# A change to a kernel

A Trainium2 kernel in raw Bass. Each change is traced through the code before it is run; then its result is given, and at the end why.

## The inputs

From the reference program:

~~~python
kernel_name = 'mk_gps_d1_gnn_r32_a7fd4b'
~~~

The reference program's inputs, by name, type and shape:

~~~text
x: float32 [10000, 512]
src: int32 [10000]
dst: int32 [10000]
L0_gnn_label: int32 [1]
L0_gnn_W1_l: float32 [512, 512]
L0_gnn_W1_r: float32 [512, 512]
L0_gnn_b1: float32 [512]
L0_gnn_W2_l: float32 [512, 512]
L0_gnn_W2_r: float32 [512, 512]
L0_gnn_b2: float32 [512]
L0_mix_w_qkv: float32 [512, 1536]
L0_mix_proj_mat: float32 [8, 64, 64]
L0_mix_w_proj: float32 [512, 512]
L0_mix_b_proj: float32 [512]
L0_ffn_Wr: float32 [512, 8]
L0_ffn_br: float32 [8]
L0_ffn_W1: float32 [8, 512, 64]
L0_ffn_b1: float32 [8, 64]
L0_ffn_W2: float32 [8, 64, 512]
L0_ffn_b2: float32 [8, 512]
~~~

## The kernel

This version passes the check below. Parts that the changes do not touch are left out, as marked.

~~~python
from contextlib import ExitStack
import concourse.bass as bass
from concourse import mybir
P = 128
D = 512
KC = D // P
TG = 4
GROUP = TG * P
N = 10000
NG = 4 * -(-N // (4 * GROUP))
NP = NG * GROUP
NT = NG * TG
PAIRS = NG // 2
TRASH = NP - P
HEADS, HD = 8, 64
EXP, EH = 8, 64
SLOTS = 21
EDGE_FROM, EDGE_EXTRA = 8, 10
AW = 520
LOW = 32
STACK = LOW + EXP
EPS = 1e-5
ALU = mybir.AluOpType
ACT = mybir.ActivationFunctionType
F32 = mybir.dt.float32
F32R = mybir.dt.float32r
I32 = mybir.dt.int32
U32 = mybir.dt.uint32
def need(eng, sem, value):
    if not (isinstance(value, int) and value <= 0):
        eng.wait_ge(sem, value)
def active(t, lag, count):
    return not isinstance(t, int) or 0 <= t - lag < count
def turns(eng, body, tail, head=1, last=0, skip=0):
    for k in range(skip, 8 * head):
        body(k // 8, k % 8)
    with eng.Fori(head, PAIRS - last) as it:
        for k in range(8):
            body(it, k)
    for k in range(8 * last):
        body(PAIRS - last + k // 8, k % 8)
    for k in range(tail):
        body(PAIRS, k)
def group_turns(eng, body, tail, head=1, last=0):
    for b in range(2 * head):
        body(b // 2, b % 2)
    with eng.Fori(head, PAIRS - last) as it:
        for b in range(2):
            body(it, b)
    for b in range(2 * last):
        body(PAIRS - last + b // 2, b % 2)
    for b in range(tail):
        body(PAIRS + b // 2, b % 2)
def quad_turns(eng, body, tail, last=0):
    for k in range(4):
        body(0, k)
    with eng.Fori(1, NG // 4 - last) as it:
        for k in range(4):
            body(it, k)
    for k in range(4 * last):
        body(NG // 4 - last + k // 4, k % 4)
    for k in range(tail):
        body(NG // 4, k)
def lagged(turn, k, lag, per=8):
    return turn + (k - lag) // per, (k - lag) % per
def build(nc, x, src, dst, w1lT, w1rT, b1, w2lT, w2rT, b2, wqT, wkT, wv, pmat, wproj, bproj,
          wr, br, f1, fb1, f2, fb2, ident_in, tri_in, bmask_in, hmask_in, trash_in, expand_in,
          iota_in, out):
    with ExitStack() as ctx:
        def sb(name, shape, dt=F32):
            return ctx.enter_context(nc.sbuf_tensor(name, shape, dt))
        def sem(name):
            return ctx.enter_context(nc.semaphore(name))
        def split_d(name, shape):
            return [nc.dram_tensor(f"{name}_{n}_d", shape, F32) for n in ("high", "low")]
        hT_d = split_d("hT", [NG, P, KC * GROUP])
        w1l_d, w2r_d, f1_d, f2_d = (split_d(w, [P, KC * D]) for w in ("w1l", "w2r", "f1", "f2"))
        q_d = nc.dram_tensor("q_d", [NG, P, KC * GROUP], F32)
        r_d = nc.dram_tensor("r_d", [NG, P, KC * GROUP], F32)
        agg1_d = nc.dram_tensor("agg1_d", [NP, AW], F32)
        agg2_d = nc.dram_tensor("agg2_d", [NP, D], F32)
        y_d = nc.dram_tensor("y_d", [NP, D], F32)
        part_d = nc.dram_tensor("part_d", [NG, P, TG * D], F32)
        agg1_g = agg1_d.ap().rearrange("(g p j) w -> g p (j w)", p=P, j=TG)
        agg2_g = agg2_d.ap().rearrange("(g p j) w -> g p (j w)", p=P, j=TG)
        y_g = y_d.ap().rearrange("(g p j) w -> g p (j w)", p=P, j=TG)
        x_g = x.rearrange("(g p j) w -> g p (j w)", p=P, j=TG)
# ... lines 88 to 91 left out
        bank = [ctx.enter_context(nc.psum_tensor(f"bank{i}", [P, D], F32)) for i in range(8)]
# ... lines 93 to 102 left out
        KS = sb("KS", [P, KC, STACK])
# ... lines 104 to 107 left out
        def at(name, first, count=1, dt=F32, shape=None):
            return nc.alloc_sbuf_tensor_at(name, shape or [P, count, TG, D], dt,
                                           offset=base + int(first * TG * D * 4))
        def halves(name, first, count=1):
            return [at(f"{name}_high", first, count, F32R), at(f"{name}_low", first + count, count, F32R)]
# ... lines 113 to 117 left out
        E = at("head_expand", 9.5, dt=F32R, shape=[P, KC, P])
# ... lines 119 to 142 left out
        def router(name, place, cols, dt=F32):
            return nc.alloc_sbuf_tensor_at(name, [P, TG, cols], dt,
                                           offset=base + (19 * TG * D + 2 * D + 128 + place * TG * EXP) * 4)
# ... lines 146 to 155 left out
        G = sb("G", [P, 4, D])
        G_low = nc.alloc_sbuf_tensor_at("G_low", [P, 4, D], F32R, offset=nc.sbuf_base - 4 * D * 4)
        S = sb("S", [P, 4, P], F32R)
# ... lines 159 to 162 left out
        O = sb("O", [P, 4, AW])
# ... lines 164 to 173 left out
        def pair(name):
            return [sem(f"{name}{b}") for b in range(2)]
# ... lines 176 to 230 left out
        def prepared(eng):
            eng.drain().then_inc(s_prep, 1)
            eng.wait_ge(s_prep, 5)
        def need_apart(eng, sem, value):
            need(eng, sem, value)
            if not isinstance(value, int):
                eng.sem_inc(s_past[eng.engine], 1)
        def flat(buf, b=0):
            return buf[:, b].rearrange("p c n -> p (c n)").bitcast(F32)
        def chunks(psum):
            return psum[:, :].rearrange("p (c n) -> p c n", c=KC)
        def low_half(eng, out_, full, high):
            return eng.tensor_tensor(out_, full, high.bitcast(F32), ALU.subtract)
        def kpn(w):
            return w.rearrange("(c p) n -> p c n", p=P)
        LAG = ({"gather": 2, "stats": 4, "norm": 5, "build": 5, "high": 5, "sum": 6, "scatter": 7},
               {"gather": 0, "build": 2, "high": 2, "sum": 3, "scatter": 4})
        mix_edges, done = [], 0
        for t in range(32):
            now = 0 if t < EDGE_FROM else 1 + (t % 2 if EDGE_EXTRA <= t < 32 else 0)
            mix_edges.append([(s // 8, s % 8) for s in range(done, done + now)])
            done += now
        ahead = done - 32
        def edge_steps(turn, k):
            t = 8 * turn + k
            if isinstance(t, int) and t < 32:
                return mix_edges[t]
            return [lagged(turn, k, -ahead)] if active(t, -ahead, NT + 5) else []
        def item(ph, turn, k, what):
            lag = LAG[ph][what]
            t = 8 * turn + k
            if not active(t, lag, NT):
                return None
            turn_l, kk = lagged(turn, k, lag)
            return t - lag, turn_l, kk // 4, kk % 4
        def edge_load(sp, ph, turn, b):
            g = 2 * turn + b
            need(sp, e_s, ph * NT + 4 * g - 4)
            need(sp, e_gl, ph * NT + 4 * g - 4)
            for to, of in ((esrc[:, b, :], src_g[g]), (edst[:, b, :], dst_g[g]),
                           (erow[:, b, :], dst_row[g].to_broadcast([P, GROUP]))):
                sp.dma_start(to, of).then_inc(e_in[b], 16)
        def gather(pool, ph, i, turn, b, j, table):
            if j == 0:
                need_apart(pool, e_in[b], 48 * (ph * PAIRS + turn + 1))
            need_apart(pool, e_mm, ph * NT + i - 3)
            pool.indirect_dma_start(G[:, j, :], None, table,
                                    bass.IndirectOffsetOnAxis(ap=esrc[:, b, j:j + 1], axis=0)
                                    ).then_inc(e_g[j], 16)
        def edge_gather(pool, ph, turn, k, table, skip=0):
            it = item(ph, turn, k, "gather")
            if it and not (isinstance(it[0], int) and it[0] < skip):
                gather(pool, ph, *it, table)
        def edge_scatter(pool, ph, turn, k, agg, width):
            it = item(ph, turn, k, "scatter")
            if it:
                i, _, _, j = it
                if ph == 0 and isinstance(i, int) and i == 0:
                    pool.wait_ge(s_z1, 16 * NG)
                need_apart(pool, e_o, ph * NT + i + 1)
                need_apart(pool, e_sc, 16 * (ph * NT + i))
                pool.indirect_dma_start(agg, bass.IndirectOffsetOnAxis(ap=eidx[:, j, 0:1], axis=0),
                                        O[:, j, 0:width], None, compute_op=ALU.add).then_inc(e_sc, 16)
# ... lines 294 to 319 left out
        def edge_pe(pe, ph, turn, k, psum):
            it = item(ph, turn, k, "sum")
            if it:
                i, _, _, j = it
                pe.wait_ge(e_s, ph * NT + i + 1)
                need(pe, e_o, ph * NT + i)
                pe.wait_ge(e_gl, ph * NT + i + 1)
                pe.matmul(psum, S[:, j, :], G_high[:, j % 2, :], start=True, stop=False)
                pe.matmul(psum, S[:, j, :], G_low[:, j, :], start=False, stop=True).then_inc(e_mm, 1)
        def edge_out(act, ph, turn, k, psum):
            it = item(ph, turn, k, "sum")
            if it:
                i, _, _, j = it
                act.wait_ge(e_mm, ph * NT + i + 1)
                need(act, e_sc, 16 * (ph * NT + i - 3))
                act.copy(O[:, j, 0:D], psum).then_inc(e_o, 1)
        def edge_high(act, ph, turn, k):
            it = item(ph, turn, k, "high")
            if it:
                i, turn1, b, j = it
                if ph == 0:
                    act.wait_ge(e_n, i + 1)
                else:
                    act.wait_ge(e_g[j], 16 * (NT // 4 + 2 * turn1 + b + 1))
                need(act, e_mm, ph * NT + i - 1)
                act.copy(G_high[:, j % 2, :], G[:, j, :]).then_inc(e_gh, 1)
        def edge_low(pool, ph, turn, k):
            it = item(ph, turn, k, "high")
            if it:
                i, _, _, j = it
                pool.wait_ge(e_gh, ph * NT + i + 1)
                low_half(pool, G_low[:, j, :], G[:, j, :], G_high[:, j % 2, :]).then_inc(e_gl, 1)
# ... lines 352 to 363 left out
        def _(sp):
# ... lines 365 to 386 left out
            def nodes(turn, k):
# ... lines 388 to 416 left out
                if isinstance(t, int) and t == NT - 2:
                    sp.wait_ge(a_tr, NT - TG)
                    sp.wait_ge(a_xl, NT - TG)
                    sp.dma_start(wps[:, 0], kpn(wproj)).then_inc(s_fw, 16)
            turns(sp, nodes, 7, head=5, last=1)
            sp.wait_ge(a_rp, NT)
            sp.wait_ge(s_kept, 32 * 4)
# ... lines 424 to 429 left out
            def hid_in(turn, b):
                g = 2 * turn + b
                sp.dma_start(flat(rin, b), r_d[g]).then_inc(b_rin[b], 16)
                sp.dma_start(bagg[:, b].rearrange("p j w -> p (j w)"), agg1_g[g]).then_inc(b_agg[b], 16)
# ... lines 434 to 438 left out
            def hidden(turn, b):
# ... lines 440 to 462 left out
                if isinstance(g, int) and g == 3:
                    sp.dma_start(flat(phq[0]), q_d[0]).then_inc(m_ph[0], 16)
            group_turns(sp, hidden, 1, head=2, last=1)
            for b in range(2):
                sp.wait_ge(b_yst[b], 16 * PAIRS)
# ... lines 468 to 473 left out
            sp.dma_start(craw[0:EXP, 2, :], expand_in.rearrange("e c p -> e (c p)")).then_inc(s_craw, 16)
            def mix(turn, k):
                b, j = k // 4, k % 4
                g = 2 * turn + b
                first = isinstance(g, int)
                if active(g, 1, NG) and j == 0 and not (first and g < 3):
                    turn1, b1_ = lagged(turn, b, 1, 2)
                    sp.wait_ge(m_p, 4 * (g - 2))
                    for n in range(2):
                        sp.dma_start(flat(mhT[n], b1_), hT_d[n][g - 1]).then_inc(m_ht[b1_], 16)
                if j == 1:
                    if active(g, 3, NG):
                        sp.wait_ge(m_po, 4 * (g - 2))
                        sp.dma_start(part_d[g - 3], flat(mx_, 1 - b)).then_inc(m_st[1 - b], 16)
                    if active(g, 1, NG) and not (first and g < 3):
                        turn1, b1_ = lagged(turn, b, 1, 2)
                        sp.wait_ge(m_st[b1_], 16 * turn1)
                        sp.dma_start(flat(mx_, b1_), x_g[g - 1]).then_inc(m_x[b1_], 16)
                if active(g, -1, NG) and j == 2 and not (first and g < 1):
                    turn1, b1_ = lagged(turn, b, -1, 2)
                    sp.wait_ge(m_qz, 4 * g)
                    sp.dma_start(flat(phq[b1_]), q_d[2 * turn1 + b1_]).then_inc(m_ph[b1_], 16)
                for turn_e, ke in edge_steps(turn, k):
                    if ke % 4 == 2:
                        turn1, b1_ = lagged(turn_e, ke // 4, -1, 2)
                        g1 = 2 * turn1 + b1_
                        if active(g1, 0, NG) and not (isinstance(g1, int) and g1 < 2):
                            edge_load(sp, 1, turn1, b1_)
                if first and g == 5 and j == 3:
                    sp.wait_ge(s_csp, 5)
                    for n in range(2):
                        sp.dma_start(flat(F1[n]), f1_d[n][:]).then_inc(s_f, 16)
            turns(sp, mix, 5, head=4, last=1)
            sp.wait_ge(m_p, NT - TG)
            sp.wait_ge(e_sc, 16 * 2 * NT)
            sp.dma_start(flat(fa[0]), agg2_g[0]).then_inc(f_a[0], 16)
            sp.wait_ge(m_qz, NT)
            sp.dma_start(flat(fx[0]), part_d[0]).then_inc(f_p[0], 16)
            mix(PAIRS, 5)
            sp.wait_ge(m_p, NT)
            sp.dma_start(flat(fa[1]), agg2_g[1]).then_inc(f_a[1], 16)
            mix(PAIRS + 1, 1)
            sp.wait_ge(m_st[0], 16 * PAIRS)
            sp.dma_start(flat(fx[1]), part_d[1]).then_inc(f_p[1], 16)
# ... lines 518 to 520 left out
            def ffn(turn, k):
                g, b = 4 * turn + k, k % 2
                if active(g, 0, NG) and not (isinstance(g, int) and g < 2):
                    need(sp, f_st[k], 16 * turn)
                    sp.dma_start(flat(fx[k]), part_d[g]).then_inc(f_p[k], 16)
                    need(sp, f_tr, 4 * (g - 1))
                    sp.dma_start(flat(fa[b]), agg2_g[g]).then_inc(f_a[b], 16)
                if active(g, 2, NG):
                    sp.wait_ge(f_out, 4 * (g - 1))
                    sp.dma_start(out_g[g - 2], flat(fx[(k - 2) % 4])).then_inc(f_st[(k - 2) % 4], 16)
            quad_turns(sp, ffn, 2)
            for k in range(4):
                sp.wait_ge(f_st[k], 16 * NG // 4)
        @block.gpsimd
        def _(pool):
            pool.memset(zs[:, :].bitcast(F32), 0.0)
            pool.memset(E[:, :, :].bitcast(F32), 0.0)
            pool.memset(zero[:, :], 0.0).then_inc(s_zero, 1)
            pool.memset(O[:, :, :], 0.0)
            pool.memset(nhalf[:, :], -0.5)
            pool.memset(mv[:, :, :], 1.0)
            pool.memset(ones[:, :], 1.0)
            pool.memset(acc[:, :], 0.0)
            for j in range(TG):
                gather(pool, 0, j, 0, 0, j, x)
            prepared(pool)
            def split(i, q):
                high, lo = (h[:, 0, q, :] for h in splits[i][1])
                pool.wait_ge(s_hi, 4 * i + q + 1)
                low_half(pool, lo, raw[:, 0, q, :], high).then_inc(s_split, 1)
            def nodes(turn, k):
                t = 8 * turn + k
                slot = 2 * (k % 2)
                if active(t, 0, NT + 4):
                    need_apart(pool, a_s2, t + 1)
                    pool.tensor_scalar(veps[:, slot:slot + 2], mv[:, slot:slot + 2, 1], EPS, None, ALU.add
                                       ).then_inc(a_ve, 1)
                    pool.wait_ge(a_ve, t + 1)
                    pool.tensor_tensor(rs[:, slot:slot + 2], veps[:, slot:slot + 2], nhalf[:, slot:slot + 2],
                                       ALU.pow).then_inc(a_s3, 1)
                edge_scatter(pool, 0, turn, k, agg1_d.ap(), AW)
                if active(t, 2, NT):
                    turn2, k2 = lagged(turn, k, 2)
                    pool.wait_ge(a_xh, t - 1)
                    need(pool, a_T, t - 5)
                    low_half(pool, axr[1][:, 0, k2 % 4, :], ax[:, k2 // 4, k2 % 4, :], axr[0][:, 0, k2 % 4, :]
                             ).then_inc(a_xl, 1)
                if active(t, 4, NT):
                    rows = 128 if not (isinstance(t, int) and t - 4 >= NT - TG) else (N - (NP - GROUP)) // TG
                    pool.wait_ge(a_phi, t - 3)
                    need(pool, a_ks, t - 4)
                    pool.tensor_tensor(acc[0:rows, :], acc[0:rows, :], low[0:rows, k % 4, :], ALU.add
                                       ).then_inc(a_ks, 1)
                edge_low(pool, 0, turn, k)
                edge_gather(pool, 0, turn, k, x, skip=TG)
                if isinstance(t, int) and t in quarter:
                    split(*quarter[t])
            turns(pool, nodes, 7, head=5)
            pool.wait_ge(e_sc, 16 * NT)
            for b in range(2):
                pool.wait_ge(b_yst[b], 16 * PAIRS)
            pool.wait_ge(s_z2, 16 * NG)
            def mix(turn, k):
                t = 8 * turn + k
                for te in edge_steps(turn, k):
                    edge_low(pool, 1, *te)
                    edge_gather(pool, 1, *te, y_d.ap())
                    edge_scatter(pool, 1, *te, agg2_d.ap(), D)
                if isinstance(t, int) and t == 10:
                    pool.tensor_scalar(expand[:, :, :].rearrange("p c n -> p (c n)"),
                                       trash[:, 0:1].to_broadcast([P, D]), 0.0, None, ALU.mult)
                    pool.tensor_scalar(fb2s[:, :], trash[:, 0:1].to_broadcast([P, D]), 0.0, None,
                                       ALU.mult).then_inc(s_zf, 1)
                    pool.memset(lgT[:, :], 0.0).then_inc(s_zf, 1)
                    for b in range(2):
                        pool.tensor_scalar(maskT[:, b, :], trash[:, 0:1].to_broadcast([P, GROUP]), 0.0, None,
                                           ALU.mult).then_inc(s_zf, 1)
            turns(pool, mix, 5, head=4, last=1)
            pool.wait_ge(e_sc, 16 * 2 * NT)
            def ffn(turn, b):
                for j in range(TG):
                    t = 4 * (2 * turn + b) + j
                    need_apart(pool, f_s2, t + 1)
                    pool.tensor_scalar(veps[:, j:j + 1], mv[:, j, 1:2], EPS, None, ALU.add
                                       ).then_inc(f_ve, 1)
                    pool.wait_ge(f_ve, t + 1)
                    pool.tensor_tensor(rs[:, j:j + 1], veps[:, j:j + 1], nhalf[:, j:j + 1], ALU.pow
                                       ).then_inc(f_s3, 1)
            group_turns(pool, ffn, 0)
        @block.scalar
        def _(act):
            for i in range(2 * KC):
                act.wait_ge(k_pe, i + 1)
                act.copy((Wk if i < KC else Wq)[0][:, 0, i % KC, :], bank[i][:, :]).then_inc(k_hi, 1)
            act.wait_ge(s_w, 16 * (len(consts) + 2))
            act.wait_ge(s_zero, 1)
            for o in (0, LOW):
                act.copy(E[o:o + HEADS, :, :].rearrange("e c p -> e (c p)"), low[o:o + HEADS, 0, :])
            prepared(act)
            def nodes(turn, k):
                t, b, j = 8 * turn + k, k // 4, k % 4
                if active(t, 4, NT):
                    act.wait_ge(a_phi, t - 3)
                    need(act, a_T, t - 5)
                    act.copy(aph[0][:, k % 2, :], low[:, k % 4, :]).then_inc(a_ph, 1)
                if active(t, 2, NT):
                    turn2, k2 = lagged(turn, k, 2)
                    act.wait_ge(a_xn, t - 1)
                    need(act, a_T, t - 5)
                    act.copy(axr[0][:, 0, k2 % 4, :], ax[:, k2 // 4, k2 % 4, :]).then_inc(a_xh, 1)
                if active(t, 6, NT):
                    turn6, k6 = lagged(turn, k, 6)
                    qr = qbuf[:, 0, k6 % 4, :]
                    act.wait_ge(a_qp, t - 5)
                    need(act, a_qr[k6 % 4], 32 * (2 * turn6 + k6 // 4))
                    act.activation(qr, bank[6][:, :], ACT.Relu, scale=-1.0).then_inc(a_qmin, 1)
                    act.wait_ge(a_qmin, t - 5)
                    act.activation(qr, qr, ACT.Exp, scale=-1.0).then_inc(a_qexp, 1)
                edge_out(act, 0, turn, k, bank[5][:, :])
                edge_high(act, 0, turn, k)
                if active(t, 3, NT):
                    lo = low[:, (k - 3) % 4, :]
                    act.wait_ge(a_kp, t - 2)
                    need(act, a_pl, t - 6)
                    need(act, a_ks, t - 6)
                    act.activation(lo, bank[7][:, :], ACT.Relu, scale=-1.0).then_inc(a_min, 1)
                    act.wait_ge(a_min, t - 2)
                    act.activation(lo, lo, ACT.Exp, scale=-1.0).then_inc(a_exp, 1)
                if active(t, 2, NT):
                    turn2, k2 = lagged(turn, k, 2)
                    b2_, j2 = k2 // 4, k2 % 4
                    act.wait_ge(a_tr, t - 1)
                    if j2 == 0:
                        g2 = 2 * turn2 + b2_
                        need(act, a_qp, 4 * (g2 - 1))
                        need(act, a_rp, 4 * (g2 - 1))
                        need(act, a_kp, 4 * (g2 - 1))
                    act.copy(xT[0][:, b2_, :, j2 * P:(j2 + 1) * P], chunks(bank[5])).then_inc(a_ev, 1)
                if active(t, 6, NT):
                    turn6, k6 = lagged(turn, k, 6)
                    act.wait_ge(a_rp, t - 5)
                    need(act, a_qr[k6 % 4], 32 * (2 * turn6 + k6 // 4))
                    act.copy(rbuf[:, 0, k6 % 4, :], bank[4][:, :]).then_inc(a_re, 1)
                if isinstance(t, int) and t in quarter:
                    i, q = quarter[t]
                    if q == 0:
                        act.wait_ge(s_raw, 16 * (i + 1))
# ... lines 668 to 670 left out
                    act.copy(splits[i][1][0][:, 0, q, :], raw[:, 0, q, :]).then_inc(s_hi, 1)
            turns(act, nodes, 7, head=5)
            act.wait_ge(a_T, NT)
            for i in range(KC // 2, KC):
# ... lines 675 to 678 left out
                    act.wait_ge(c_mb, 1)
                act.copy(M[0][:, 0, c, :], m0 if c == 0 else bank[c][:, :]).then_inc(c_mh, 1)
            act.wait_ge(s_late, 16 * len(late))
            act.wait_ge(s_z2, 16 * NG)
            for j in range(4):
                act.wait_ge(a_qr[j], 32 * NG)
            act.wait_ge(c_ml, KC)
            def y_out(turn, b, j):
                act.wait_ge(b_y, 4 * (2 * turn + b) + j + 1)
                act.copy(by[:, b, j, :], bank[4 + j % 2][:, :]).then_inc(b_yo, 1)
            def hidden(turn, b):
                g = 2 * turn + b
                if active(g, 0, NG):
                    for j in range(TG):
                        act.wait_ge(b_tr, 4 * g + j + 1)
                        if j == 0:
                            need(act, b_h, 4 * g)
                        act.copy(baT[0][:, 0, :, j * P:(j + 1) * P], chunks(bank[means[j]])).then_inc(b_ev, 1)
                if active(g, 1, NG):
                    turn1, b1_ = lagged(turn, b, 1, 2)
                    need(act, b_yst[b1_], 16 * turn1)
                    for j in range(TG):
                        y_out(turn1, b1_, j)
                if active(g, 0, NG):
                    for o in range(KC):
                        act.wait_ge(b_hs, 4 * g + o + 1)
                        act.activation(low[:, o, :], low[:, o, :], ACT.Tanh, bias=b1c[:, o:o + 1]
                                       ).then_inc(b_th, 1)
                        if o == 0:
                            need(act, b_y, 4 * g)
                            need(act, b_hst, 32 * g)
                        act.wait_ge(b_th, 4 * g + o + 1)
                        act.copy(bhT[0][:, 0, o, :], low[:, o, :]).then_inc(b_hh, 1)
            group_turns(act, hidden, 0, head=2)
            act.wait_ge(b_hl, NT)
            def mix(turn, k):
                t = 8 * turn + k
                edges = edge_steps(turn, k)
                for te in edges[0:1]:
                    edge_high(act, 1, *te)
                if active(t, 1, NT) and k % 4 == 1:
                    g = 2 * turn + k // 4
                    act.wait_ge(m_z, g + 1)
                    need(act, m_zb, 4 * g)
                    act.copy(zs[0:STACK, :], pd[0:STACK, :]).then_inc(m_zh, 1)
                if active(t, 3, NT):
                    turn3, kk = lagged(turn, k, 3)
                    act.wait_ge(m_qz, t - 2)
                    need(act, m_p, 4 * (2 * turn3 + kk // 4 - 1))
                    act.copy(mqz[0][:, kk // 4, kk % 4, :], low[:, kk % 4, :]).then_inc(m_qh, 1)
                for te in edges[0:1]:
                    edge_out(act, 1, *te, bank[7][:, :])
                for te in edges[1:]:
                    edge_high(act, 1, *te)
                    edge_out(act, 1, *te, bank[7][:, :])
                if isinstance(t, int) and t == 16:
                    act.wait_ge(s_zf, 1)
                    act.wait_ge(s_craw, 64)
                    raw_wr = craw[:, 0, 0:KC * EXP].rearrange("p (c e) -> p c e", c=KC)
                    act.copy(wrs[:, :, 0, :], raw_wr).then_inc(s_csp, 1)
                    act.copy(fb2s[LOW:STACK, :], craw[LOW:STACK, 1, :])
                    act.copy(fb2s[0:EXP, :], craw[0:EXP, 1, :]).then_inc(s_csp, 1)
                    act.copy(expand[0:EXP, :, :].rearrange("e c p -> e (c p)"), craw[0:EXP, 2, :]
                             ).then_inc(s_csp, 1)
            act.wait_ge(b_yst[1], 16 * (PAIRS - 1))
            for j, steps in enumerate(((0, 1), (2, 3), (4,), ())):
                y_out(PAIRS - 1, 1, j)
                for k in steps:
                    mix(0, k)
            turns(act, mix, 5, head=4, last=1, skip=5)
            act.wait_ge(s_zf, 4)
            def ffn(turn, k):
                g, b = 4 * turn + k, k % 2
                if active(g, 1, NG):
                    for c in range(KC):
                        act.wait_ge(f_h1, 4 * (g - 1) + c + 1)
                        need(act, f_hl, 4 * (g - 2) + c + 1)
                        act.activation(frelu[:, 0, c, :], bank[2 + c % 2][:, :], ACT.Relu,
                                       bias=fb1c[:, c:c + 1]).then_inc(f_re, 1)
                        act.wait_ge(f_hm, 4 * (g - 1) + c + 1)
                        if c == 0:
                            need(act, f_h2, 4 * (g - 1))
                        act.copy(fhm[0][:, 0, c, :], frelu[:, 0, c, :]).then_inc(f_hh, 1)
                if active(g, 0, NG):
                    for j in range(TG):
                        act.wait_ge(f_tr, 4 * g + j + 1)
                        if j == 0:
                            need(act, f_h1, 4 * (g - 1))
                        act.copy(fxT[0][:, b, :, j * P:(j + 1) * P], chunks(bank[turned[j]])).then_inc(f_ev, 1)
                    act.wait_ge(f_r, g + 1)
                    need(act, f_lt, g)
                    act.activation(lgT[0:2 * EXP, :], bank[5][0:2 * EXP, :], ACT.Identity, bias=brc[:, 0:1]
                                   ).then_inc(f_l, 1)
                    act.wait_ge(f_d, g + 1)
                    act.activation(tope[:, :, 0], topd[:, :, 0], ACT.Exp).then_inc(f_e, 1)
                    act.wait_ge(f_mt, g + 1)
                    act.copy(maskT[0:STACK, b, :], bank[5][0:STACK, :]).then_inc(f_mtc, 1)
            quad_turns(act, ffn, 1)
        @block.vector
        def _(dve):
            dve.memset(blockP[:, :, :], 0.0).then_inc(s_z, 1)
            for i in range(2 * KC):
                dve.wait_ge(k_hi, i + 1)
                w = Wk if i < KC else Wq
                low_half(dve, w[1][:, 0, i % KC, :], bank[i][:, :], w[0][:, 0, i % KC, :]).then_inc(k_lo, 1)
            dve.wait_ge(s_w, 16 * (len(consts) + 2))
            dve.tensor_tensor(bias[:, :], bias[:, :], low[:, 1, :], ALU.add)
            prepared(dve)
            def nodes(turn, k):
                t, b, j = 8 * turn + k, k // 4, k % 4
                slot = 2 * (k % 2)
                edge = item(0, turn, k, "stats")
                if active(t, 0, NT + 4):
                    need(dve, a_s2, t)
                if active(t, 0, NT):
                    if j == 0:
                        dve.wait_ge(a_x[b], 16 * (turn + 1))
                    dve.bn_stats(st[:, :], ax[:, b, j, :]).then_inc(a_s1, 1)
                if edge:
                    i, turn4, b4, j4 = edge
                    dve.wait_ge(e_g[j4], 16 * (2 * turn4 + b4 + 1))
                    dve.bn_stats(est[:, :], G[:, j4, :]).then_inc(e_st, 1)
                need(dve, a_s3, t - 1)
                if active(t, 0, NT):
                    need_apart(dve, a_s1, t + 1)
                    last = dve.bn_aggr(mv[:, slot, :], st[:, :])
                if edge:
                    need_apart(dve, e_st, t - 3)
                    last = dve.bn_aggr(mv[:, slot + 1, :], est[:, :])
                if active(t, 0, NT + 4):
                    last.then_inc(a_s2, 1)
                if active(t, 4, NT):
                    dve.wait_ge(a_ph, t - 3)
                    need(dve, a_T, t - 5)
                    low_half(dve, aph[1][:, k % 2, :], low[:, k % 4, :], aph[0][:, k % 2, :]).then_inc(a_pl, 1)
                edge_build(dve, 0, turn, k)
                if active(t, 1, NT):
                    turn1, k1 = lagged(turn, k, 1)
                    xr = ax[:, k1 // 4, k1 % 4, :]
# ... lines 818 to 836 left out
                if active(t, 2, NT):
# ... lines 838 to 840 left out
                    low_half(dve, xT[1][:, k2 // 4, :, cols], chunks(bank[5]), xT[0][:, k2 // 4, :, cols]
                             ).then_inc(a_tl, 1)
            turns(dve, nodes, 6, head=5)
            dve.wait_ge(a_T, NT)
            for i in range(KC // 2):
# ... lines 846 to 865 left out
            def mean(turn, b):
                g = 2 * turn + b
                agg = bagg[:, b]
                dve.wait_ge(b_agg[b], 16 * (turn + 1))
                dve.tensor_scalar(rd[:, b, :], agg[:, :, D], 1.0, None, ALU.max).then_inc(b_d, 1)
                dve.wait_ge(b_d, 2 * g + 1)
                dve.reciprocal(rd[:, b, :], rd[:, b, :]).then_inc(b_d, 1)
                dve.wait_ge(b_d, 2 * g + 2)
                dve.tensor_copy(rdeg[:, bass.ds(4 * g, TG)], rd[:, b, :])
                for j in range(TG):
                    dve.tensor_scalar(agg[:, j, 0:D], agg[:, j, 0:D], rd[:, b, j:j + 1], None,
                                      ALU.mult).then_inc(b_ag, 1)
            def hidden(turn, b):
                g = 2 * turn + b
                if isinstance(g, int) and g == 0:
                    mean(0, 0)
                for j in range(TG):
                    dve.wait_ge(b_ev, 4 * g + j + 1)
                    cols = slice(j * P, (j + 1) * P)
                    low_half(dve, baT[1][:, 0, :, cols], chunks(bank[means[j]]), baT[0][:, 0, :, cols]
                             ).then_inc(b_al, 1)
                if active(g, -1, NG):
                    mean(*lagged(turn, b, -1, 2))
                def low_of(o):
                    dve.wait_ge(b_hh, 4 * g + o + 1)
                    low_half(dve, bhT[1][:, 0, o, :], low[:, o, :], bhT[0][:, 0, o, :]).then_inc(b_hl, 1)
                for o in range(KC):
                    if o == 0:
                        dve.wait_ge(b_rin[b], 16 * (turn + 1))
                    dve.wait_ge(b_h, 4 * g + o + 1)
                    dve.tensor_tensor(low[:, o, :], bank[2 + o % 2][:, :], rin[:, b, o, :], ALU.add
                                      ).then_inc(b_hs, 1)
                    if o >= 1:
                        low_of(o - 1)
                low_of(KC - 1)
            group_turns(dve, hidden, 0, head=2, last=1)
            def mix(turn, k):
                t = 8 * turn + k
                if active(t, 3, NT):
                    turn3, kk = lagged(turn, k, 3)
                    dve.wait_ge(m_zb, t - 2)
                    dve.tensor_tensor(low[:, kk % 4, :], phq[kk // 4][:, 0, kk % 4, :], bank[kk % 2][:, :],
                                      ALU.mult).then_inc(m_qz, 1)
                for te in edge_steps(turn, k):
                    edge_build(dve, 1, *te)
                if active(t, 9, NT):
                    turn9, kk = lagged(turn, k, 9)
                    xr = mx_[:, kk // 4, kk % 4, :]
                    if kk % 4 == 0:
                        dve.wait_ge(m_x[kk // 4], 16 * (turn9 + 1))
                    dve.wait_ge(m_p, t - 8)
                    dve.tensor_tensor(xr, bank[4 + kk % 2][:, :], xr, ALU.add).then_inc(m_po, 1)
                if active(t, 4, NT):
                    turn4, kk = lagged(turn, k, 4)
                    dve.wait_ge(m_qh, t - 3)
                    low_half(dve, mqz[1][:, kk // 4, kk % 4, :], low[:, kk % 4, :],
                             mqz[0][:, kk // 4, kk % 4, :]).then_inc(m_ql, 1)
                if active(t, 0, NT) and k % 4 == 0:
                    g = 2 * turn + k // 4
                    dve.wait_ge(m_den, g + 1)
                    need(dve, m_zl, g)
                    dve.reciprocal(pd[0:STACK, :], bank[2][0:STACK, :]).then_inc(m_z, 1)
                if active(t, 1, NT) and k % 4 == 1:
                    g = 2 * turn + k // 4
                    dve.wait_ge(m_zh, g + 1)
                    low_half(dve, zs[LOW:STACK, :], pd[LOW:STACK, :], zs[LOW:STACK, :]).then_inc(m_zl, 1)
                if isinstance(t, int) and t == 17:
                    dve.wait_ge(s_csp, 3)
                    low_half(dve, wrs[:, :, 1, :], craw[:, 0, 0:KC * EXP].rearrange("p (c e) -> p c e", c=KC),
                             wrs[:, :, 0, :]).then_inc(s_csp, 1)
                    high = fb2s[LOW:STACK, :]
                    low_half(dve, high, craw[LOW:STACK, 1, :], high).then_inc(s_csp, 1)
            turns(dve, mix, 9, head=4, last=1)
            def pre(turn, k, j):
                g, b = 4 * turn + k, k % 2
                if not active(g, 0, NG):
                    return
                x2, xn = fx[k][:, 0, j, :], fa[b][:, 0, j, :]
                t = 4 * g + j
                if j == 0:
                    dve.wait_ge(f_p[k], 16 * (turn + 1))
                    dve.wait_ge(f_a[b], 16 * (2 * turn + k // 2 + 1))
                    dve.tensor_copy(rd[:, b, :], rdeg[:, bass.ds(4 * g, TG)]).then_inc(f_rd, 1)
                    dve.wait_ge(f_rd, g + 1)
                dve.scalar_tensor_tensor(x2, xn, rd[:, b, j:j + 1], x2, ALU.mult, ALU.add
                                         ).then_inc(f_x2, 1)
                dve.wait_ge(f_x2, t + 1)
                dve.bn_stats(st[:, :], x2).then_inc(f_s1, 1)
                need_apart(dve, f_s1, t + 1)
                dve.bn_aggr(mv[:, j, :], st[:, :]).then_inc(f_s2, 1)
            def norm(turn, k, j):
                g = 4 * turn + k
                if active(g, 0, NG):
                    dve.wait_ge(f_s3, 4 * g + j + 1)
                    dve.tensor_scalar(fa[k % 2][:, 0, j, :], fx[k][:, 0, j, :], mv[:, j, 0:1],
                                      rs[:, j:j + 1], ALU.subtract, ALU.mult).then_inc(f_xn, 1)
            for j in range(TG):
                pre(0, 0, j)
            for j in range(TG):
                norm(0, 0, j)
            def ffn(turn, k):
                g, b, k1 = 4 * turn + k, k % 2, (k - 1) % 4
                def out_tile(j):
                    dve.wait_ge(f_h2, 4 * (g - 1) + j + 1)
                    x2 = fx[k1][:, 0, j, :]
                    dve.tensor_tensor(x2, bank[6 + j % 2][:, :], x2, ALU.add).then_inc(f_out, 1)
                for c in range(KC):
                    if active(g, 1, NG):
                        dve.wait_ge(f_re, 4 * (g - 1) + c + 1)
                        dve.wait_ge(f_m, 4 * (g - 1) + c + 1)
                        hm = frelu[:, 0, c, :]
                        dve.tensor_tensor(hm, hm, bank[4][:, :], ALU.mult).then_inc(f_hm, 1)
                        dve.wait_ge(f_hh, 4 * (g - 1) + c + 1)
                        low_half(dve, fhm[1][:, 0, c, :], frelu[:, 0, c, :], fhm[0][:, 0, c, :]
                                 ).then_inc(f_hl, 1)
                if active(g, 0, NG):
                    for j in range(TG):
                        cols = slice(j * P, (j + 1) * P)
                        dve.wait_ge(f_ev, 4 * g + j + 1)
                        low_half(dve, fxT[1][:, b, :, cols],
                                 bank[turned[j]][:, :].rearrange("p (c n) -> p c n", c=KC),
                                 fxT[0][:, b, :, cols]).then_inc(f_tl, 1)
                nxt = turn + (k + 1) // 4, (k + 1) % 4
                if active(g, 1, NG):
                    out_tile(0)
                pre(*nxt, 0)
                pre(*nxt, 1)
                if active(g, 1, NG):
                    out_tile(1)
                if active(g, 0, NG):
                    dve.wait_ge(f_lt, g + 1)
                    dve.tensor_copy(lg2[:, :, :], bank[4][:, :].rearrange("p (j e) -> p j e", j=TG)[:, :, 0:2 * EXP]
                                    ).then_inc(f_ch, 1)
                    dve.wait_ge(f_ch, 7 * g + 1)
                    dve.tensor_tensor(lg[:, :, :], lg2[:, :, 0:EXP], lg2[:, :, EXP:], ALU.add
                                      ).then_inc(f_ch, 1)
                    need_apart(dve, f_ch, 7 * g + 2)
                    for j in range(TG):
                        ins = dve.max(mx[:, j, :], lg[:, j, :])
                    ins.then_inc(f_ch, 1)
                    dve.wait_ge(f_ch, 7 * g + 3)
                    dve.tensor_tensor(topd[:, :, 0], mx[:, :, 0], mx[:, :, 0], ALU.subtract).then_inc(f_d, 1)
# ... lines 1008 to 1033 left out
        def _(pe):
# ... lines 1035 to 1044 left out
            THREE = ((0, 0), (0, 1), (1, 0))
            def product(out_, lhs, rhs, start=True, stop=True, fourth=None):
                for c in range(KC):
                    if c == KC - 1 and fourth:
                        pe.wait_ge(*fourth)
                    for i, (l, r) in enumerate(THREE):
                        last = pe.matmul(out_, lhs(l, c), rhs(r, c), start=start and c == 0 and i == 0,
                                         stop=stop and c == KC - 1 and i == 2)
                return last
            def turn_tile(psum, row):
                for c in range(KC):
                    last = pe.transpose(psum[:, c * P:(c + 1) * P], row[:, c * P:(c + 1) * P], ident[:, :])
                return last
            def nodes(turn, k):
# ... lines 1059 to 1090 left out
                if active(t, 5, NT):
# ... lines 1092 to 1101 left out
                    last.then_inc(a_T, 1)
            turns(pe, nodes, 6, head=5)
            pe.wait_ge(a_ks, NT)
            pe.wait_ge(a_re, NT)
# ... lines 1106 to 1127 left out
            def y_product(g, j):
                need(pe, b_yo, 4 * (g - 1) + j - 1)
                product(bank[4 + j % 2][:, :], lambda n, c: bhT[n][:, 0, c, j * P:(j + 1) * P],
                        lambda n, c: W2l[n][:, 0, c, :], fourth=(b_hl, 4 * g) if j == 0 else None
                        ).then_inc(b_y, 1)
            def hidden(turn, b):
# ... lines 1134 to 1140 left out
                    pe.wait_ge(b_hl, 4 * g - 1)
                    for j in range(TG):
                        y_product(g, j)
                if active(g, 0, NG):
                    if isinstance(g, int) and g == 0:
                        pe.wait_ge(s_w1l, 32)
                    for o in range(KC):
                        need(pe, b_hs, 4 * g + o - 1)
                        if o == 0:
                            pe.wait_ge(b_al, 4 * (g + 1))
                        product(bank[2 + o % 2][:, :], lambda n, c: W1l[n][:, 0, c, o * P:(o + 1) * P],
                                lambda n, c: baT[n][:, 0, c, :]).then_inc(b_h, 1)
            group_turns(pe, hidden, 0, head=2)
            def denominators(turn, b):
                g = 2 * turn + b
                pe.wait_ge(m_ph[b], 16 * (turn + 1))
                need(pe, m_z, g)
                for c in range(KC):
                    last = pe.matmul(bank[2][0:STACK, :], KS[:, c, :], phq[b][:, 0, c, :],
                                     start=c == 0, stop=c == KC - 1)
                last.then_inc(m_den, 1)
            def spread(turn, k):
                t = 8 * turn + k
                if active(t, 2, NT):
                    turn2, k2 = lagged(turn, k, 2)
                    if k2 % 4 == 0:
                        pe.wait_ge(m_zl, 2 * turn2 + k2 // 4 + 1)
                    need(pe, m_qz, t - 3)
                    pe.matmul(bank[k2 % 2][:, :], E[:, k2 % 4, :], zs[:, :], start=True, stop=True
                              ).then_inc(m_zb, 1)
            pe.wait_ge(b_hs, NT - 1)
            denominators(0, 0)
            pe.wait_ge(b_hl, NT - 1)
            y_product(NG, 0)
            denominators(0, 1)
            y_product(NG, 1)
            spread(0, 2)
            spread(0, 3)
            y_product(NG, 2)
            spread(0, 4)
            spread(0, 5)
            y_product(NG, 3)
            pe.wait_ge(b_yo, NT)
            pe.wait_ge(s_w2r, 32)
            def mix(turn, k):
                t, b, j = 8 * turn + k, k // 4, k % 4
                late = isinstance(t, int) and t == 8
                if active(t, 0, NT) and j == 0 and not late:
                    denominators(turn, b)
                spread(turn, k)
                edges = edge_steps(turn, k)
                for te in edges[0:1]:
                    edge_pe(pe, 1, *te, bank[7][:, :])
                if active(t, 8, NT):
                    turn8, kk = lagged(turn, k, 8)
                    b8, j8 = kk // 4, kk % 4
                    if j8 == 0:
                        pe.wait_ge(m_ht[b8], 32 * (turn8 + 1))
                        pe.wait_ge(m_ql, t - 8 + 4)
                    need(pe, m_po, t - 9)
                    pp, cols = bank[4 + j8 % 2][:, :], slice(j8 * P, (j8 + 1) * P)
                    product(pp, lambda n, c: mhT[n][:, b8, c, cols], lambda n, c: W2r[n][:, 0, c, :],
                            stop=False)
                    product(pp, lambda n, c: mqz[n][:, b8, c, cols], lambda n, c: M[n][:, 0, c, :],
                            start=False).then_inc(m_p, 1)
                if late:
                    denominators(turn, b)
                for te in edges[1:]:
                    edge_pe(pe, 1, *te, bank[7][:, :])
            turns(pe, mix, 8, head=4, last=1, skip=6)
            pe.wait_ge(s_csp, 5)
            pe.wait_ge(e_o, 2 * NT)
            pe.wait_ge(m_qz, NT)
            def ffn(turn, k):
                g, b, b1_ = 4 * turn + k, k % 2, (k - 1) % 2
                def second_layer(j):
                    if not active(g, 1, NG):
                        return
                    need(pe, f_out, 4 * (g - 1) + j - 1)
                    po, cols = bank[6 + j % 2][:, :], slice(j * P, (j + 1) * P)
                    pe.matmul(po, maskT[:, b1_, cols], fb2s[:, :], start=True, stop=False)
                    if j == 0:
                        pe.wait_ge(f_hl, 4 * g - 1)
                    product(po, lambda n, c: fhm[n][:, 0, c, cols], lambda n, c: F2[n][:, 0, c, :],
                            start=False, fourth=(f_hl, 4 * g) if j == 0 else None).then_inc(f_h2, 1)
                if isinstance(g, int) and g == 1:
                    pe.wait_ge(s_f, 64)
                if active(g, 1, NG):
                    pe.wait_ge(f_tl, 4 * g)
                    for c in range(KC):
                        need(pe, f_re, 4 * (g - 1) + c - 1)
                        product(bank[2 + c % 2][:, :], lambda n, i: F1[n][:, 0, i, c * P:(c + 1) * P],
                                lambda n, i: fxT[n][:, b1_, i, :]).then_inc(f_h1, 1)
                        if c == 0:
                            pe.wait_ge(f_mtc, g)
                        need(pe, f_hm, 4 * (g - 1) + c)
                        pe.matmul(bank[4][:, :], expand[:, c, :], maskT[:, b1_, :], start=True, stop=True
                                  ).then_inc(f_m, 1)
                if active(g, 0, NG):
                    for j in range(TG):
                        pe.wait_ge(f_xn, 4 * g + j + 1)
                        if j == 3:
                            need(pe, f_re, 4 * g - 1)
                        if isinstance(g, int) and g == 0 and j == 2:
                            pe.wait_ge(m_po, NT)
                        turn_tile(bank[turned[j]], fa[b][:, 0, j, :]).then_inc(f_tr, 1)
                second_layer(0)
                if active(g, 0, NG):
                    pe.wait_ge(f_tl, 4 * (g + 1))
                    for c in range(KC):
                        for n in range(2):
                            last = pe.matmul(bank[5][0:2 * EXP, :],
                                             wrs[:, c, :, :].rearrange("p n e -> p (n e)"),
                                             fxT[n][:, b, c, :], start=c == 0 and n == 0,
                                             stop=c == KC - 1 and n == 1)
                    last.then_inc(f_r, 1)
                second_layer(1)
                if active(g, 0, NG):
                    need_apart(pe, f_l, g + 1)
                    for j in range(TG):
                        last = pe.transpose(bank[4][:, j * P:(j + 1) * P], lgT[:, j * P:(j + 1) * P], ident[:, :])
                    last.then_inc(f_lt, 1)
                second_layer(2)
                second_layer(3)
                if active(g, 0, NG):
                    need_apart(pe, f_oh, g + 1)
                    for j in range(TG):
                        last = pe.transpose(bank[5][0:STACK, j * P:(j + 1) * P], onehot[:, j, :], ident[:, :])
                    last.then_inc(f_mt, 1)
            quad_turns(pe, ffn, 1)
def kernel(x, src, dst, L0_gnn_label, L0_gnn_W1_l, L0_gnn_W1_r, L0_gnn_b1, L0_gnn_W2_l, L0_gnn_W2_r,
           L0_gnn_b2, L0_mix_w_qkv, L0_mix_proj_mat, L0_mix_w_proj, L0_mix_b_proj, L0_ffn_Wr, L0_ffn_br,
           L0_ffn_W1, L0_ffn_b1, L0_ffn_W2, L0_ffn_b2):
    import numpy as np
    import concourse.bacc as bacc
    from concourse.bass_utils import run_bass_kernel_spmd
    def lay(a):
        return np.ascontiguousarray(a)
    p = np.arange(P)
# ... lines 1280 to 1287 left out
    arrays = {
# ... lines 1289 to 1306 left out
        "expand_in": (np.arange(EXP * EH).reshape(1, KC, P) // EH
                      == np.arange(EXP)[:, None, None]).astype(np.float32),
        "iota_in": np.tile(np.where(np.arange(STACK) % LOW < EXP, np.arange(STACK) % LOW, -1
# ... lines 1310 to 1313 left out
    for name, a in arrays.items():
        feeds["in_" + name] = a
        args[name] = nc.dram_tensor("in_" + name, a.shape, mybir.dt.from_np(a.dtype),
                                    kind="ExternalInput").ap()
    out = nc.dram_tensor("out", (NP, D), F32, kind="ExternalOutput").ap()
# ... lines 1319 to 1322 left out
~~~

## The check

Each version is built for the chip and then run in the instruction-level simulator with its race detector on. The run must end, and the outputs must be finite and agree with the reference within bounds. A version can fail by a data race, a semaphore race, a deadlock, NaN or inf, wrong values, a read of memory that it has not written, or a refusal by the build. The simulator fills memory that was never written with NaN and refuses most reads of bytes that still belong to an earlier tile.

## Change 1, to the kernel above

~~~diff
--- before.py
+++ after.py
@@ -15,7 +15,7 @@
 HEADS, HD = 8, 64
 EXP, EH = 8, 64
 SLOTS = 21
-EDGE_FROM, EDGE_EXTRA = 8, 10
+EDGE_FROM, EDGE_EXTRA = 0, 32
 AW = 520
 LOW = 32
 STACK = LOW + EXP
~~~

### Trace

1. The diff has one hunk.
 - `EDGE_FROM, EDGE_EXTRA` goes from 8, 10 to 0, 32. This feeds `mix_edges`, `done` and `ahead`, and so every `edge_steps` call in phase 1 on SP, GpSimd, ScalarE, VectorE and TensorE. Among the semaphores touched by position: `e_in`, `e_g`, `e_gh`, `e_gl`, `e_s`, `e_mm`, `e_o`, `e_sc`. Among the buffers: `G`, `G_high`, `G_low`, `S`, `O`, bank 7. No shape or address changes.

2. Constants: N = 10000 and 4 * GROUP = 2048 give NG = 20, NP = 10240, NT = 80, PAIRS = 10.
 Old table: t = 0..7 empty, t = 8 and 9 one step each, t = 10..31 give 22 + 11 = 33 steps, so done = 35 and ahead = 3.
 New table: `t < EDGE_FROM` is never true and `EDGE_EXTRA <= t < 32` is empty, so each t holds exactly step (t // 8, t % 8); done = 32, ahead = 0. From t = 32, `lagged(turn, k, 0)` returns (turn, k) and `active(t, 0, NT + 5)` ends at t = 84. The table is continuous at the join. The tails reach t = 84 on GpSimd and ScalarE (tail 5), and further on VectorE and TensorE, so no step is lost at the end.

3. Does every engine execute the steps of t = 0..7, which used to be empty?
 GpSimd and VectorE start at t = 0 (`turns(pool, mix, 5, head=4, last=1)`, `turns(dve, mix, 9, head=4, last=1)`). ScalarE runs `mix(0, k)` for k = 0..4 inside the last `y_out` loop, then `skip=5`.
 TensorE does `turns(pe, mix, 8, head=4, last=1, skip=6)`. Its hand-written prologue holds only `denominators`, `y_product` and `spread`; it has no `edge_pe`. So t = 0..5 never reach `edge_pe`.
 With "sum" lag 3, steps 3, 4, 5 are items 0, 1, 2 of phase 1. TensorE never issues their two matmuls or their `e_mm` increments.

4. What waits on those increments? `edge_out` has `act.wait_ge(e_mm, ph * NT + i + 1)`, so item 0 needs e_mm >= 81, while phase 0 supplies one per tile, 80. TensorE's first phase-1 sum is at t = 6, item 3, behind `need(pe, e_o, ph * NT + i)`, that is e_o >= 83. e_o can pass 80 only after ScalarE has passed its wait for e_mm >= 81. Each waits for the other, with no other printed incrementer of either semaphore. That cycle is closed.

5. Is there an earlier stall? ScalarE's closing loop is `enumerate(((0, 1), (2, 3), (4,), ()))`. After `hidden`, b_yo is 76 (groups 0..18). `y_out(9, 1, 0)` makes 77, `mix(0, 0)` and `mix(0, 1)` have no active edge item ("high" lag 2), `y_out(9, 1, 1)` makes 78, then `mix(0, 2)` runs `edge_high` for item 0: `act.wait_ge(e_g[j], 16 * (NT // 4 + 2 * turn1 + b + 1))`, e_g[0] >= 336. Phase 0 supplies 320.
 The missing gather is GpSimd's first in `mix`, behind `pool.wait_ge(b_yst[b], 16 * PAIRS)`, 160 for both halves. The last store of `by[:, 1]` contains tiles j = 2 and 3, which ScalarE copies only after `mix(0, 2)`. The store's own wait is in lines left out, so its exact threshold is unseen. A store that correctly waits for all four tiles can never start, and ScalarE stops here with b_yo = 78.

6. Does the conclusion need that unseen line? Suppose the gather did arrive. ScalarE then stops in `mix(0, 3)` at e_mm >= 81, still with b_yo = 78. TensorE's prologue: `y_product(NG, 3)` needs b_yo >= 4 * 19 + 2 = 78, which is met, then `pe.wait_ge(b_yo, NT)` needs 80. TensorE never enters its mix loop, so e_mm stays at 80. This cycle uses only printed lines and holds on every schedule.

7. Remaining places. SP's phase-1 `edge_load` at t = 2 is group 1, excluded by `g1 < 2`; at t = 6 it is group 2, and it waits on e_s and e_gl >= 84. That merely joins the stall. VectorE's `edge_build` is left out and is not needed. Bank 7 before the stall: TensorE issues no phase-1 edge matmul, so no new bank conflict appears. The Trainium skill describes the engines as separate instruction streams tied only by semaphores, so nothing else releases these waits.

8. Weighing: the shift starts edge work at t = 0, while TensorE's prologue skips six turns that are no longer empty, and ScalarE puts edge waits ahead of the last y tiles on which the phase-1 gathers depend. No earlier race or bad read was found in the printed lines. The forecast is a deadlock, met by ScalarE in `mix(0, 2)`, or in `mix(0, 3)` at the latest.

Verdict before the run: it deadlocks (chance of passing: 2 in 100).

### Result

The version deadlocked.

~~~text
DeadlockException: Deadlock detected!
simulate(): machine quiescent with 6 timeline(s) still parked — deadlock:
  Core 0: ACT waits for PL, PL waits for SP, SP waits for ACT.
  The program has branches, so an instruction said to be still to come may never run.
  Core 0: ACT is stuck at I-4785 (EventSemaphore, just before kernel.py:345): edge_gathered0 (Sem121) is 320 and must be >= 336. PL I-2298 (DMACopy, kernel.py:277) would add 16, but comes 3 instructions after I-2294, where PL is stuck; 11 more instructions would add to it.
  Core 0: PL is stuck at I-2294 (EventSemaphore, just before kernel.py:277): hid_y_stored1 (Sem183) is 144 and must be >= 160. SP I-773 (DMACopy, kernel.py:458) would add 16, but SP is stuck at it.
  Core 0: SP is stuck at I-773 (DMACopy, kernel.py:458): hid_y_out (Sem196) is 78 and must be >= 80. ACT I-4796 (TensorCopy, kernel.py:688) would add 1, but comes 7 instructions after I-4785, where ACT is stuck; 1 more instruction would add to it.
  Core 0: PE is stuck at I-14164 (EventSemaphore, just before kernel.py:1169): hid_y_out (Sem196) is 78 and must be >= 80. ACT I-4796 (TensorCopy, kernel.py:688) would add 1, but comes 7 instructions after I-4785, where ACT is stuck; 1 more instruction would add to it.
  Core 0: DVE is stuck at I-7768 (TensorTensor, kernel.py:243): mix_qz_high (Sem211) is 0 and must be >= 1. ACT I-4791 (TensorCopy, kernel.py:728) would add 1, but comes 4 instructions after I-4785, where ACT is stuck; 47 more instructions would add to it.
~~~

## Trying a fix

Steps 3 to 6 of the trace found this: `edge_gathered0` at 320 of 336, `hid_y_stored1` at 144 of 160 and `hid_y_out` at 78 of 80 are the cycle of step 5. The repair must put ScalarE's edge waits behind the last `y_out`, and also give TensorE the three sums that `skip=6` drops.

~~~diff
--- before.py
+++ after.py
@@ -742,5 +742,5 @@
                              ).then_inc(s_csp, 1)
             act.wait_ge(b_yst[1], 16 * (PAIRS - 1))
-            for j, steps in enumerate(((0, 1), (2, 3), (4,), ())):
+            for j, steps in enumerate(((0, 1), (), (), (2, 3, 4))):
                 y_out(PAIRS - 1, 1, j)
                 for k in steps:
@@ -1183,4 +1183,6 @@
             pe.wait_ge(b_yo, NT)
             pe.wait_ge(s_w2r, 32)
+            for k in range(3, 6):
+                edge_pe(pe, 1, 0, k, bank[7][:, :])
             def mix(turn, k):
                 t, b, j = 8 * turn + k, k // 4, k % 4
~~~

ScalarE now copies all four y tiles before its first edge wait. `mix(0, 0)` and `mix(0, 1)` stay early for `m_zh`, and the last `y_product` needs no `m_qh`. TensorE supplies items 0 to 2, so `e_mm` goes on from 80 to 83 and item 3 follows at t = 6. The risk is a left-out load or a place shared with the edge buffers that relied on the late start. The printed waits cover bank 7, so a pass is likely. Chance of passing: 84 in 100.

The patched version passed the check.

The pass confirms that the two hunks together are enough. It tests neither alone and was not run on a chip. By the code this cures both waits, and the edge table stays as the change set it. ScalarE gives up running `mix(0, 2)` to `mix(0, 4)` between the last y copies. TensorE now takes three sums ahead of its mix loop. Those sums wait on `e_s`, which the left-out lines of `edge_build` must raise, so that they come in time rests on the check and not on printed code. The left-out load or shared place that the try named was a guess at risk, and the check found no such fault.

## Why change 1 failed

The rule that decides comes from the code and the message: an engine's stream does not pass an unmet wait. An increment that others need before they can meet that wait therefore has to stand in front of it. In the passing kernel `EDGE_FROM` = 8 left t = 0 to 7 empty, so neither hand-written prologue held or skipped edge work.

A chip would hang too, since the semaphore waits are its own (not run).

The trace in hindsight. The forecast was right, and step 5 decided it. Its doubt about the unseen store threshold is settled: SP waits for 80. TensorE's wait for 80 in step 6 is printed too. Step 7 is false in one place: the edge load on SP "merely joins the stall", but SP is parked at the earlier store in `hidden` and never reaches that load. The second cycle of steps 3, 4 and 6, on `e_mm` at 81, is sound by the code, though the failing run stops before it. The patched version supplies its missing sums, but no run showed that cycle alone.

To carry over. When a software-pipelined schedule is shifted earlier, check every engine's hand-written prologue: which turns it skips, and which waits now land ahead of the increments that finish the previous phase.
